# A change to a kernel

A Trainium2 kernel in Tile. Each change is traced through the code before it is run; then its result is given, and at the end why.

## The inputs

From the reference program:

~~~python
kernel_name = 'mk_flamingo_gated_d2_seqx_r4_74d05b'
~~~

The reference program's inputs, by name, type and shape:

~~~text
x: float32 [8, 256, 256]
ctx_512: float32 [8, 120, 128]
g_xattn: float32 [2]
g_ffn: float32 [2]
L0_xattn_Wq: float32 [256, 256]
L0_xattn_bq: float32 [256]
L0_xattn_Wk: float32 [128, 256]
L0_xattn_bk: float32 [256]
L0_xattn_Wv: float32 [128, 256]
L0_xattn_bv: float32 [256]
L0_ffn_gate_w: float32 [12, 256]
L0_ffn_expert_bias: float32 [12]
L0_ffn_w1: float32 [8, 512, 256]
L0_ffn_w2: float32 [8, 256, 512]
L1_xattn_Wq: float32 [256, 256]
L1_xattn_bq: float32 [256]
L1_xattn_Wk: float32 [128, 256]
L1_xattn_bk: float32 [256]
L1_xattn_Wv: float32 [128, 256]
L1_xattn_bv: float32 [256]
L1_xattn_Wo: float32 [256, 256]
L1_xattn_bo: float32 [256]
L1_ffn_weight: float32 [256, 256]
L1_ffn_bias: float32 [256]
~~~

## The kernel

This version passes the check below.

~~~python
import math
from contextlib import ExitStack
import concourse.bass as bass
import concourse.tile as tile
from concourse import bass_isa, mybir
from concourse.masks import make_identity
from concourse._compat import with_exitstack
F32 = mybir.dt.float32
BF16 = mybir.dt.bfloat16
I32 = mybir.dt.int32
AF = mybir.ActivationFunctionType
ALU = mybir.AluOpType
AX = mybir.AxisListType
P = 128
B, S, D = 8, 256, 256
SK, KD = 120, 128
DC = D // P
NT = 4
G = NT * P
NG = B * S // G
BG = G // S
TB = S // P
NE, NZ, DFF = 8, 4, 512
ET = NE + NZ
FC = DFF // P
H, DK = 16, 16
HC = P // DK
EPS = 1e-5
FP8_MAX = 448.0
@with_exitstack
def flamingo_gated(ctx: ExitStack, tc: tile.TileContext, a: dict, out: bass.AP):
    nc = tc.nc
    PSUM = bass.MemoryType.PSUM
    const = ctx.enter_context(tc.tile_pool(name="const", bufs=1))
    wts = ctx.enter_context(tc.tile_pool(name="wts", bufs=1))
    res = ctx.enter_context(tc.tile_pool(name="res", bufs=1))
    work = ctx.enter_context(tc.tile_pool(name="work", bufs=2))
    small = ctx.enter_context(tc.tile_pool(name="small", bufs=3))
    ps = ctx.enter_context(tc.tile_pool(name="ps", bufs=1, space=PSUM))
    first = ExitStack()
    att0 = first.enter_context(tc.tile_pool(name="att0", bufs=2))
    def big(name):
        return ps.tile([P, 2, 512], F32, tag="big", bufs=3, name=name)
    def one(name, shape=(P, 512), dtype=F32):
        return ps.tile(list(shape), dtype, tag="one", bufs=2, name=name)
    xs = []
    x_in = a["x"].rearrange("b s d -> (b s) d")
    for g in range(NG):
        xs.append(res.tile([P, NT, D], F32, name=f"x_{g}"))
    def load_x(g):
        nc.sync.dma_start(
            out=xs[g],
            in_=x_in[g * G : (g + 1) * G, :].rearrange("(c p) d -> p c d", p=P),
        )
    def load_rows(name, key, cols, pool=wts):
        n = a[key].shape[0] // P
        t = pool.tile([P, n, cols], F32, name=name, bufs=1)
        nc.sync.dma_start(out=t, in_=a[key].rearrange("(c p) e -> p c e", p=P))
        return t
    def load_col(name, key):
        t = const.tile([P, DC], F32, name=name)
        with nc.allow_non_contiguous_dma(reason="a bias of 256 words, once"):
            nc.gpsimd.dma_start(out=t, in_=a[key].rearrange("(c p) -> p c", p=P))
        return t
    def load_row(name, t, key):
        nc.gpsimd.dma_start(out=t, in_=a[key].partition_broadcast(t.shape[0]))
    load_x(0)
    ctxT = att0.tile([P, B * SK], F32, name="ctxT", bufs=1)
    nc.sync.dma_start(out=ctxT, in_=a["ctxT"])
    wk = att0.tile([P, 2, D], F32, name="wk", bufs=1)
    wv = att0.tile([P, 2, D], F32, name="wv", bufs=1)
    for i in range(2):
        nc.sync.dma_start(out=wk[:, i, :], in_=a[f"L{i}_xattn_Wk"])
        nc.sync.dma_start(out=wv[:, i, :], in_=a[f"L{i}_xattn_Wv"])
    wq0 = load_rows("wq0", "L0_xattn_Wq", D, att0)
    for g in range(1, NG):
        load_x(g)
    gate = load_rows("gate", "gate_wT", ET)
    w1, w2 = [], []
    for e in range(NE):
        t1 = wts.tile([P, DC, DFF], F32, name=f"w1_{e}")
        nc.sync.dma_start(out=t1, in_=a["w1T"][e].rearrange("(c p) f -> p c f", p=P))
        t2 = wts.tile([P, FC, D], F32, name=f"w2_{e}")
        nc.sync.dma_start(out=t2, in_=a["w2T"][e].rearrange("(c p) d -> p c d", p=P))
        w1.append(t1)
        w2.append(t2)
    wq1 = load_rows("wq1", "L1_xattn_Wq", D)
    wo1 = load_rows("wo1", "L1_xattn_Wo", D)
    wf = load_rows("wf", "ffn_wT", D)
    bq = [load_col(f"bq{i}", f"L{i}_xattn_bq") for i in range(2)]
    bk = [load_col(f"bk{i}", f"L{i}_xattn_bk") for i in range(2)]
    gt = const.tile([P, 4], F32, name="gt")
    load_row("gx", gt[:, 0:2], "g_xattn")
    load_row("gf", gt[:, 2:4], "g_ffn")
    bv = const.tile([SK, 2, D], F32, name="bv")
    for i in range(2):
        load_row("bv", bv[:, i, :], f"L{i}_xattn_bv")
    ebias = const.tile([P, ET], F32, name="ebias")
    load_row("ebias", ebias, "L0_ffn_expert_bias")
    bo = const.tile([P, D], F32, name="bo")
    load_row("bo", bo, "L1_xattn_bo")
    bf = const.tile([P, D], F32, name="bf")
    load_row("bf", bf, "L1_ffn_bias")
    ident = const.tile([P, P], F32, name="ident")
    make_identity(nc, ident)
    identb = const.tile([P, P], BF16, name="identb")
    nc.vector.tensor_copy(identb, ident)
    mhalf = const.tile([P, NT], F32, name="mhalf")
    nc.gpsimd.memset(mhalf, -0.5)
    hmask = const.tile([P, HC], F32, name="hmask")
    nc.gpsimd.memset(hmask, 1.0)
    nc.gpsimd.affine_select(
        out=hmask, in_=hmask, compare_op=ALU.is_ge, fill=0.0, base=0,
        pattern=[[-DK, HC]], channel_multiplier=1,
    )
    nc.gpsimd.affine_select(
        out=hmask, in_=hmask, compare_op=ALU.is_ge, fill=0.0, base=DK - 1,
        pattern=[[DK, HC]], channel_multiplier=-1,
    )
    place_i = const.tile([P, ET], I32, name="place_i")
    nc.gpsimd.iota(place_i, pattern=[[1, ET]], base=-ET, channel_multiplier=0)
    place = const.tile([P, ET], F32, name="place")
    nc.vector.tensor_copy(place, place_i)
    tg = const.tile([P, 4], F32, name="tg")
    nc.scalar.activation(tg, gt, AF.Tanh)
    g_x = [tg[:, 0:1], tg[:, 1:2]]
    g_f = [tg[:, 2:3], tg[:, 3:4]]
    kT = [
        pool.tile([P, DC, B * SK], F32, name=f"kT{i}", bufs=1)
        for i, pool in enumerate((att0, res))
    ]
    KN = B * SK // 2
    for i in range(2):
        for ec in range(DC):
            pk = big(f"pk_{i}_{ec}")
            for n in range(2):
                nc.tensor.matmul(
                    pk[:, n, :KN], wk[:, i, ec * P : (ec + 1) * P],
                    ctxT[:, n * KN : (n + 1) * KN], start=True, stop=True,
                )
            nc.vector.tensor_scalar(
                kT[i][:, ec, :].rearrange("p (n k) -> p n k", n=2), pk[:, :, :KN],
                bk[i][:, ec : ec + 1], None, ALU.add,
            )
    v0 = att0.tile([SK, B, D], F32, name="v0", bufs=1)
    v1 = res.tile([SK, B, H, DK + 1], F32, name="v1")
    nc.gpsimd.memset(v1[:, :, :, DK : DK + 1], 1.0)
    for b in range(B):
        pv = one(f"pv_{b}")
        nc.tensor.matmul(
            pv[:SK, :], ctxT[:, b * SK : (b + 1) * SK], wv.rearrange("p i e -> p (i e)"),
            start=True, stop=True,
        )
        nc.vector.tensor_tensor(v0[:, b, :], pv[:SK, :D], bv[:, 0, :], ALU.add)
        nc.vector.tensor_tensor(
            v1[:, b, :, 0:DK], pv[:SK, D:].rearrange("p (h k) -> p h k", h=H),
            bv[:, 1, :].rearrange("p (h k) -> p h k", h=H), ALU.add,
        )
    def layernorm(x, dst, name):
        st = small.tile([P, NT, 6], F32, tag="ln_st", name=f"st_{name}")
        mv = small.tile([P, NT, 2], F32, tag="ln_mv", name=f"mv_{name}")
        for c in range(NT):
            nc.vector.bn_stats(st[:, c, :], x[:, c, :])
            nc.vector.bn_aggr(mv[:, c, :], st[:, c, :])
        ve = small.tile([P, NT], F32, tag="ln_ve", name=f"ve_{name}")
        nc.vector.tensor_scalar(ve, mv[:, :, 1], EPS, None, ALU.add)
        rstd = small.tile([P, NT], F32, tag="ln_rs", name=f"rs_{name}")
        nc.gpsimd.tensor_tensor(rstd, ve, mhalf, ALU.pow)
        for c in range(NT):
            nc.vector.tensor_scalar(
                dst[:, c, :], x[:, c, :], mv[:, c, 0:1], rstd[:, c : c + 1],
                ALU.subtract, ALU.mult,
            )
    def transposed(src, dst, name):
        pt = big(f"pt_{name}")
        for dc in range(DC):
            for c in range(NT):
                nc.tensor.transpose(
                    pt[:, dc, c * P : (c + 1) * P], src[:, c, dc * P : (dc + 1) * P], ident
                )
        nc.scalar.copy(dst, pt)
    def queries(w, b, xT, name):
        pq = big(f"pq_{name}")
        qT = work.tile([P, DC, G], F32, tag="qT", name=f"qT_{name}", bufs=4)
        for ec in range(DC):
            for dc in range(DC):
                nc.tensor.matmul(
                    pq[:, ec, :], w[:, dc, ec * P : (ec + 1) * P], xT[:, dc, :],
                    start=(dc == 0), stop=(dc == DC - 1),
                )
            nc.scalar.activation(
                qT[:, ec, :], pq[:, ec, :], AF.Identity, bias=b[:, ec : ec + 1]
            )
        return qT
    def fp8_scale(most, name):
        al = small.tile([P, 1], F32, tag="q_all", name=f"al_{name}")
        nc.gpsimd.partition_all_reduce(al, most, P, bass_isa.ReduceOp.max)
        s = const.tile([P, 1], F32, name=f"s_{name}")
        nc.vector.tensor_scalar(al, al, 1e-12, None, ALU.max)
        nc.vector.reciprocal(s, al)
        nc.vector.tensor_scalar(s, s, FP8_MAX, FP8_MAX, ALU.mult, ALU.min)
        inv = const.tile([P, 1], F32, name=f"inv_{name}")
        nc.vector.reciprocal(inv, s)
        return s, inv
    def quantised(pool, src, s, dst, n, name):
        y = pool.tile([P, n], F32, tag="q_y", name=f"qy_{name}")
        m = pool.tile([P, n], F32, tag="q_m", name=f"qm_{name}")
        nc.vector.tensor_scalar(y, src, s, FP8_MAX, ALU.mult, ALU.min)
        nc.vector.tensor_scalar(
            m.bitcast(I32), y.bitcast(I32), 0x7F800000, None, ALU.bitwise_and
        )
        nc.vector.tensor_scalar(m, m, 2.0**-6, 1.5 * 2.0**20, ALU.max, ALU.mult)
        nc.vector.scalar_tensor_tensor(y, y, -FP8_MAX, m, ALU.max, ALU.add)
        nc.vector.tensor_tensor(dst, y, m, ALU.subtract)
    wmax = small.tile([P, 1], F32, tag="wmax", name="wmax")
    nc.vector.tensor_reduce(wmax, wf, AX.XY, ALU.max, apply_absolute_value=True)
    s_w, inv_w = fp8_scale(wmax, "w")
    wqT = const.tile([P, DC, D], BF16, name="wqT")
    quantised(
        att0, wf.rearrange("p c e -> p (c e)"), s_w, wqT.rearrange("p c e -> p (c e)"), DC * D, "w"
    )
    xnT2, gates = [], []
    def in_steps(parts):
        live, coming = [], list(parts)
        while live or coming:
            live = coming[:1] + live
            coming = coming[1:]
            live = [part for part in live if next(part, part) is not part]
    def attend0(g):
        x = xs[g]
        xn = work.tile([P, NT, D], F32, tag="xn", bufs=3, name=f"xn_{g}")
        layernorm(x, xn, f"a{g}")
        xT = work.tile([P, DC, G], F32, tag="xT", name=f"xT_{g}")
        transposed(xn, xT, f"a{g}")
        qT = queries(wq0, bq[0], xT, f"a{g}")
        sc = one(f"sc_{g}", (P, NT, SK))
        for c in range(NT):
            b = g * BG + c // TB
            for ec in range(DC):
                nc.tensor.matmul(
                    sc[:, c, :], qT[:, ec, c * P : (c + 1) * P],
                    kT[0][:, ec, b * SK : (b + 1) * SK],
                    start=(ec == 0), stop=(ec == DC - 1),
                )
        nmax = small.tile([P, NT], F32, tag="nmax", name=f"nmax_{g}")
        nc.vector.tensor_reduce(nmax, sc, AX.X, ALU.max, negate=True)
        es = att0.tile([P, NT, SK], F32, tag="es", name=f"es_{g}")
        ssum = small.tile([P, NT], F32, tag="ssum", name=f"ssum_{g}")
        for c in range(NT):
            nc.scalar.activation(
                es[:, c, :], sc[:, c, :], AF.Exp, bias=nmax[:, c : c + 1],
                accum_out=ssum[:, c : c + 1],
            )
        yield
        pe = one(f"pe_{g}", (SK, G))
        for c in range(NT):
            nc.tensor.transpose(pe[:, c * P : (c + 1) * P], es[:, c, :], ident)
        eT = att0.tile([SK, G], F32, tag="eT", name=f"eT_{g}")
        nc.vector.tensor_copy(eT, pe)
        po = big(f"po_{g}").rearrange("p n (c d) -> p (n c) d", d=D)
        for c in range(NT):
            nc.tensor.matmul(
                po[:, c, :], eT[:, c * P : (c + 1) * P], v0[:, g * BG + c // TB, :],
                start=True, stop=True,
            )
        rs = small.tile([P, NT], F32, tag="rs", name=f"rs_{g}")
        nc.vector.reciprocal(rs, ssum)
        nc.vector.tensor_scalar(rs, rs, g_x[0], None, ALU.mult)
        for c in range(NT):
            nc.vector.scalar_tensor_tensor(
                x[:, c, :], po[:, c, :], rs[:, c : c + 1], x[:, c, :], ALU.mult, ALU.add
            )
        xn = work.tile([P, NT, D], F32, tag="xn", bufs=3, name=f"xn2_{g}")
        layernorm(x, xn, f"b{g}")
        yield
        xT = res.tile([P, DC, G], F32, name=f"xnT2_{g}")
        transposed(xn, xT, f"b{g}")
        xnT2.append(xT)
        pl = one(f"pl_{g}", (P, NT, ET))
        for c in range(NT):
            for dc in range(DC):
                nc.tensor.matmul(
                    pl[:, c, :], xT[:, dc, c * P : (c + 1) * P], gate[:, dc, :],
                    start=(dc == 0), stop=(dc == DC - 1),
                )
        def t3(tag):
            return small.tile([P, NT, ET], F32, tag=tag, name=f"{tag}_{g}")
        def t2(tag):
            return small.tile([P, NT], F32, tag=tag, name=f"{tag}_{g}")
        def wide(t):
            return t.unsqueeze(2).to_broadcast([P, NT, ET])
        places = place.unsqueeze(1).to_broadcast([P, NT, ET])
        def first_max(lg, n):
            m, at = t2(f"m{n}"), t2(f"at{n}")
            eq, oh = t3(f"eq{n}"), t3(f"oh{n}")
            nc.vector.tensor_reduce(m, lg, AX.X, ALU.max)
            nc.vector.tensor_tensor(eq, lg, wide(m), ALU.is_equal)
            nc.vector.tensor_tensor(eq, eq, places, ALU.mult)
            nc.vector.tensor_reduce(at, eq, AX.X, ALU.min)
            nc.vector.tensor_tensor(oh, places, wide(at), ALU.is_equal)
            return m, oh
        lg = t3("lg")
        nc.vector.tensor_tensor(
            lg, pl, ebias.unsqueeze(1).to_broadcast([P, NT, ET]), ALU.add
        )
        m1, oh1 = first_max(lg, 1)
        lg2 = t3("lg2")
        nc.vector.scalar_tensor_tensor(lg2, oh1, -3.0e38, lg, ALU.mult, ALU.add)
        m2, oh2 = first_max(lg2, 2)
        ed, wa, wb = t2("ed"), t2("wa"), t2("wb")
        nc.vector.tensor_tensor(ed, m2, m1, ALU.subtract)
        nc.scalar.activation(ed, ed, AF.Exp)
        nc.vector.tensor_scalar(wa, ed, 1.0, None, ALU.add)
        nc.vector.reciprocal(wa, wa)
        nc.vector.tensor_scalar(wa, wa, g_f[0], None, ALU.mult)
        nc.vector.tensor_tensor(wb, ed, wa, ALU.mult)
        wt = res.tile([P, NT, ET], F32, name=f"wt_{g}")
        nc.vector.tensor_tensor(wt, oh1, wide(wa), ALU.mult)
        nc.vector.tensor_tensor(oh2, oh2, wide(wb), ALU.mult)
        nc.vector.tensor_tensor(wt, wt, oh2, ALU.add)
        wz = t2("wz")
        nc.vector.tensor_reduce(wz, wt[:, :, NE:], AX.X, ALU.add)
        gates.append(wt)
        for c in range(NT):
            nc.vector.scalar_tensor_tensor(
                x[:, c, :], xn[:, c, :], wz[:, c : c + 1], x[:, c, :], ALU.mult, ALU.add
            )
    in_steps([attend0(g) for g in range(NG)])
    first.close()
    def hidden(g, e):
        halves = []
        for f2 in range(FC // 2):
            ph = big(f"ph_{g}_{e}_{f2}")
            for j in range(2):
                f = 2 * f2 + j
                for dc in range(DC):
                    nc.tensor.matmul(
                        ph[:, j, :], w1[e][:, dc, f * P : (f + 1) * P], xnT2[g][:, dc, :],
                        start=(dc == 0), stop=(dc == DC - 1),
                    )
            hT = work.tile([P, 2, G], F32, tag="qT", name=f"hT_{g}_{e}_{f2}", bufs=4)
            nc.scalar.activation(hT, ph, AF.Silu)
            halves.append(hT)
        return halves
    def experts_out(g, e, hT):
        x = xs[g]
        for c in range(NT):
            py = one(f"py_{g}_{e}_{c}", (P, D))
            for f in range(FC):
                nc.tensor.matmul(
                    py, hT[f // 2][:, f % 2, c * P : (c + 1) * P], w2[e][:, f, :],
                    start=(f == 0), stop=(f == FC - 1),
                )
            nc.vector.scalar_tensor_tensor(
                x[:, c, :], py, gates[g][:, c, e : e + 1], x[:, c, :], ALU.mult, ALU.add
            )
    second = ExitStack()
    att1 = second.enter_context(tc.tile_pool(name="att1", bufs=2))
    amax = const.tile([P, NG], F32, name="amax")
    xn4 = []
    def attend1(g):
        x = xs[g]
        xn = work.tile([P, NT, D], F32, tag="xn", bufs=3, name=f"xn3_{g}")
        layernorm(x, xn, f"c{g}")
        xT = work.tile([P, DC, G], F32, tag="xT", name=f"xT3_{g}")
        transposed(xn, xT, f"c{g}")
        qT = queries(wq1, bq[1], xT, f"c{g}")
        kbd = {}
        for b in range(g * BG, (g + 1) * BG):
            t = att1.tile([P, DC, HC, SK], F32, tag="kbd", name=f"kbd_{b}")
            for ec in range(DC):
                nc.gpsimd.tensor_tensor(
                    t[:, ec, :, :],
                    kT[1][:, ec, b * SK : (b + 1) * SK].unsqueeze(1).to_broadcast([P, HC, SK]),
                    hmask.unsqueeze(2).to_broadcast([P, HC, SK]), ALU.mult,
                )
            kbd[b] = t
        cat = att1.tile([P, NT, D], F32, tag="cat", name=f"cat_{g}")
        def weights(c, ec):
            b = g * BG + c // TB
            sc = big(f"s3_{g}_{c}_{ec}")
            keys = kbd[b][:, ec, :, :].rearrange("p (n h) k -> p n (h k)", n=2)
            for n in range(2):
                nc.tensor.matmul(
                    sc[:, n, : HC // 2 * SK], qT[:, ec, c * P : (c + 1) * P], keys[:, n, :],
                    start=True, stop=True,
                )
            sv = sc[:, :, : HC // 2 * SK].rearrange("p n (h k) -> p n h k", k=SK)
            mx = small.tile([P, 2, HC // 2], F32, tag="mx", name=f"mx_{g}_{c}_{ec}")
            nc.vector.tensor_reduce(mx, sv, AX.X, ALU.max)
            es = att1.tile([P, HC, SK], F32, tag="es3", name=f"es3_{g}_{c}_{ec}")
            nc.vector.tensor_tensor(
                es.rearrange("p (n h) k -> p n h k", n=2), sv,
                mx.unsqueeze(3).to_broadcast([P, 2, HC // 2, SK]), ALU.subtract,
            )
            nc.scalar.activation(es, es, AF.Exp, scale=1.0 / math.sqrt(DK))
            return c, ec, es
        def turned(c, ec, es):
            pe = big(f"pe3_{g}_{c}_{ec}").rearrange("p n (h t) -> p (n h) t", t=P)
            for h in range(HC):
                nc.tensor.transpose(pe[:SK, h, :], es[:, h, :], ident)
            eT = att1.tile([SK, HC, P], F32, tag="eT3", name=f"eT3_{g}_{c}_{ec}")
            nc.scalar.copy(eT, pe[:SK])
            return c, ec, eT
        def values(c, ec, eT):
            b = g * BG + c // TB
            pa = one(f"pa_{g}_{c}_{ec}", (P, HC, DK + 1))
            for h in range(HC):
                nc.tensor.matmul(
                    pa[:, h, :], eT[:, h, :], v1[:, b, ec * HC + h, :], start=True, stop=True
                )
            rd = small.tile([P, HC], F32, tag="rd", name=f"rd_{g}_{c}_{ec}")
            nc.vector.reciprocal(rd, pa[:, :, DK])
            nc.vector.tensor_tensor(
                cat[:, c, ec * P : (ec + 1) * P].rearrange("p (h k) -> p h k", h=HC),
                pa[:, :, 0:DK], rd.unsqueeze(2).to_broadcast([P, HC, DK]), ALU.mult,
            )
        yield
        units = [(c, ec) for c in range(NT) for ec in range(DC)]
        weighed, across = [], []
        for n in range(len(units) + 2):
            if n < len(units):
                weighed.append(weights(*units[n]))
            if across:
                values(*across.pop(0))
            if 1 <= n <= len(units):
                across.append(turned(*weighed.pop(0)))
            yield
        cT = work.tile([P, DC, G], F32, tag="xT", name=f"cT_{g}")
        transposed(cat, cT, f"d{g}")
        po = big(f"po3_{g}").rearrange("p n (c d) -> p (n c) d", d=D)
        for c in range(NT):
            for dc in range(DC):
                nc.tensor.matmul(
                    po[:, c, :], cT[:, dc, c * P : (c + 1) * P], wo1[:, dc, :],
                    start=(dc == 0), stop=(dc == DC - 1),
                )
        nc.vector.tensor_tensor(
            cat, po, bo.unsqueeze(1).to_broadcast([P, NT, D]), ALU.add
        )
        nc.vector.scalar_tensor_tensor(x, cat, g_x[1], x, ALU.mult, ALU.add)
        xn4.append(xnT2[g].rearrange("p a (b d) -> p (a b) d", d=D))
        layernorm(x, xn4[g], f"d{g}")
        nc.vector.tensor_reduce(
            amax[:, g : g + 1], xn4[g], AX.XY, ALU.max, apply_absolute_value=True
        )
    waiting, beside = None, iter(())
    for g in range(NG):
        for e in range(NE):
            hT = hidden(g, e)
            if waiting:
                experts_out(*waiting)
                if waiting[0] != g:
                    beside = attend1(waiting[0])
            waiting = (g, e, hT)
            for _ in range(2):
                next(beside, None)
    experts_out(*waiting)
    in_steps([attend1(NG - 1)])
    second.close()
    ffn = ctx.enter_context(tc.tile_pool(name="ffn", bufs=2))
    xmax = small.tile([P, 1], F32, tag="xmax", name="xmax")
    nc.vector.tensor_reduce(xmax, amax, AX.X, ALU.max)
    s_x, inv_x = fp8_scale(xmax, "x")
    back = const.tile([P, 1], F32, name="back")
    nc.vector.tensor_tensor(back, inv_x, inv_w, ALU.mult)
    out_rows = out.rearrange("b s d -> (b s) d")
    for g in range(NG):
        xq = ffn.tile([P, NT, D], BF16, tag="xq", name=f"xq_{g}")
        quantised(
            ffn, xn4[g].rearrange("p c d -> p (c d)"), s_x, xq.rearrange("p c d -> p (c d)"),
            NT * D, f"x{g}",
        )
        pt = one(f"pt4_{g}", (P, DC, G), BF16)
        for dc in range(DC):
            for c in range(NT):
                nc.tensor.transpose(
                    pt[:, dc, c * P : (c + 1) * P], xq[:, c, dc * P : (dc + 1) * P], identb
                )
        xqT = ffn.tile([P, DC, G], BF16, tag="xqT", name=f"xqT_{g}")
        nc.scalar.copy(xqT, pt)
        pf = big(f"pf_{g}").rearrange("p n (c d) -> p (n c) d", d=D)
        for c in range(NT):
            for dc in range(DC):
                nc.tensor.matmul(
                    pf[:, c, :], xqT[:, dc, c * P : (c + 1) * P], wqT[:, dc, :],
                    start=(dc == 0), stop=(dc == DC - 1),
                )
        yb = ffn.tile([P, NT, D], BF16, tag="yb", name=f"yb_{g}")
        nc.vector.scalar_tensor_tensor(
            yb, pf, back, bf.unsqueeze(1).to_broadcast([P, NT, D]), ALU.mult, ALU.add
        )
        ot = work.tile([P, NT, D], F32, tag="xn", bufs=3, name=f"ot_{g}")
        nc.vector.scalar_tensor_tensor(ot, yb, g_f[1], xs[g], ALU.mult, ALU.add)
        nc.sync.dma_start(
            out=out_rows[g * G : (g + 1) * G, :].rearrange("(c p) d -> p c d", p=P), in_=ot
        )
_SAME = [
    "x", "g_xattn", "g_ffn",
    "L0_xattn_Wq", "L0_xattn_bq", "L0_xattn_Wk", "L0_xattn_bk", "L0_xattn_Wv", "L0_xattn_bv",
    "L0_ffn_expert_bias",
    "L1_xattn_Wq", "L1_xattn_bq", "L1_xattn_Wk", "L1_xattn_bk", "L1_xattn_Wv", "L1_xattn_bv",
    "L1_xattn_Wo", "L1_xattn_bo", "L1_ffn_bias",
]
def kernel(**inputs):
    import numpy as np
    import concourse.bacc as bacc
    from concourse.bass_utils import run_bass_kernel_spmd as run
    given = {n: np.asarray(v) for n, v in inputs.items()}
    arrays = {n: given[n] for n in _SAME}
    arrays["ctxT"] = given["ctx_512"].reshape(B * SK, KD).T
    arrays["gate_wT"] = given["L0_ffn_gate_w"].T
    arrays["w1T"] = given["L0_ffn_w1"].transpose(0, 2, 1)
    arrays["w2T"] = given["L0_ffn_w2"].transpose(0, 2, 1)
    arrays["ffn_wT"] = given["L1_ffn_weight"].T
    arrays = {f"in_{n}": np.ascontiguousarray(v) for n, v in arrays.items()}
    nc = bacc.Bacc("TRN2", target_bir_lowering=False, num_devices=1)
    aps = {
        n[3:]: nc.dram_tensor(n, v.shape, mybir.dt.from_np(v.dtype), kind="ExternalInput").ap()
        for n, v in arrays.items()
    }
    out = nc.dram_tensor("out", (B, S, D), F32, kind="ExternalOutput").ap()
    with tile.TileContext(nc) as tc:
        flamingo_gated(tc, aps, out)
    r = run(nc, [arrays], core_ids=[0])
    return r.results[0]["out"]
~~~

## The check

Each version is built for the chip and then run in the instruction-level simulator with its race detector on. The run must end, and the outputs must be finite and agree with the reference within bounds. A version can fail by a data race, a semaphore race, a deadlock, NaN or inf, wrong values, a read of memory that it has not written, or a refusal by the build. The simulator fills memory that was never written with NaN and refuses most reads of bytes that still belong to an earlier tile. Tile gives a tile its slot at its first write; tiles of one tag take their slots in the order in which the code first writes them, while other ready work may be reordered; a deadlock over slots is found when the kernel is built.

## Change 1, to the kernel above

~~~diff
--- before.py
+++ after.py
@@ -27,6 +27,10 @@
 HC = P // DK
 EPS = 1e-5
 FP8_MAX = 448.0
+T = B * S
+ROOM = T
+NB = (2 * T + NE * (P - 1)) // P
+FAR = 1 << 15
 @with_exitstack
 def flamingo_gated(ctx: ExitStack, tc: tile.TileContext, a: dict, out: bass.AP):
     nc = tc.nc
@@ -34,11 +38,17 @@
     const = ctx.enter_context(tc.tile_pool(name="const", bufs=1))
     wts = ctx.enter_context(tc.tile_pool(name="wts", bufs=1))
     res = ctx.enter_context(tc.tile_pool(name="res", bufs=1))
+    moe = ExitStack()
+    wexp = moe.enter_context(tc.tile_pool(name="wexp", bufs=1, side="right"))
     work = ctx.enter_context(tc.tile_pool(name="work", bufs=2))
     small = ctx.enter_context(tc.tile_pool(name="small", bufs=3))
-    ps = ctx.enter_context(tc.tile_pool(name="ps", bufs=1, space=PSUM))
+    first_ps = ExitStack()
+    ps = first_ps.enter_context(tc.tile_pool(name="ps", bufs=1, space=PSUM))
     first = ExitStack()
     att0 = first.enter_context(tc.tile_pool(name="att0", bufs=2))
+    dram = ctx.enter_context(tc.tile_pool(name="dram", bufs=1, space=bass.MemoryType.DRAM))
+    rows = dram.tile([NE * ROOM, D], I32, name="rows")
+    made = dram.tile([NB * P + T, D], F32, name="made")
     def big(name):
         return ps.tile([P, 2, 512], F32, tag="big", bufs=3, name=name)
     def one(name, shape=(P, 512), dtype=F32):
@@ -76,14 +86,17 @@
     for g in range(1, NG):
         load_x(g)
     gate = load_rows("gate", "gate_wT", ET)
-    w1, w2 = [], []
+    w1 = wexp.tile([P, NE, DC * DFF], F32, name="w1")
+    w2 = wexp.tile([P, NE, FC * D], F32, name="w2")
     for e in range(NE):
-        t1 = wts.tile([P, DC, DFF], F32, name=f"w1_{e}")
-        nc.sync.dma_start(out=t1, in_=a["w1T"][e].rearrange("(c p) f -> p c f", p=P))
-        t2 = wts.tile([P, FC, D], F32, name=f"w2_{e}")
-        nc.sync.dma_start(out=t2, in_=a["w2T"][e].rearrange("(c p) d -> p c d", p=P))
-        w1.append(t1)
-        w2.append(t2)
+        nc.sync.dma_start(
+            out=w1[:, e, :].rearrange("p (c f) -> p c f", c=DC),
+            in_=a["w1T"][e].rearrange("(c p) f -> p c f", p=P),
+        )
+        nc.sync.dma_start(
+            out=w2[:, e, :].rearrange("p (c d) -> p c d", c=FC),
+            in_=a["w2T"][e].rearrange("(c p) d -> p c d", p=P),
+        )
     wq1 = load_rows("wq1", "L1_xattn_Wq", D)
     wo1 = load_rows("wo1", "L1_xattn_Wo", D)
     wf = load_rows("wf", "ffn_wT", D)
@@ -121,6 +134,39 @@
     nc.gpsimd.iota(place_i, pattern=[[1, ET]], base=-ET, channel_multiplier=0)
     place = const.tile([P, ET], F32, name="place")
     nc.vector.tensor_copy(place, place_i)
+    def counted(name, shape, *patterns):
+        t = const.tile([P, *shape], F32, name=name)
+        ti = const.tile([P, *shape], I32, name=f"{name}_i")
+        for part, pattern, base, by in patterns:
+            nc.gpsimd.iota(ti[..., part], pattern=pattern, base=base, channel_multiplier=by)
+        nc.vector.tensor_copy(t, ti)
+        return t
+    where = counted(
+        "where", (T // P, ET),
+        (slice(0, NE), [[0, T // P], [ROOM, NE]], 0, 0),
+        (slice(NE, ET), [[P, T // P], [0, NZ]], FAR + NB * P, 1),
+    )
+    room = counted("room", (NE,), (slice(0, NE), [[ROOM, NE]], 0, 0))
+    block = counted("block", (NB,), (slice(0, NB), [[1, NB]], 0, 0))
+    block_row = counted("block_row", (NB,), (slice(0, NB), [[P, NB]], 0, 1))
+    before_f = const.tile([P, P], F32, name="before_f")
+    nc.gpsimd.memset(before_f, 1.0)
+    nc.gpsimd.affine_select(
+        out=before_f, in_=before_f, compare_op=ALU.is_ge, fill=0.0, base=-1,
+        pattern=[[1, P]], channel_multiplier=-1,
+    )
+    before = const.tile([P, P], BF16, name="before")
+    nc.vector.tensor_copy(before, before_f)
+    every = const.tile([P, P], BF16, name="every")
+    nc.gpsimd.memset(every, 1.0)
+    earlier = const.tile([P, NE, NE], F32, name="earlier")
+    nc.gpsimd.memset(earlier, 1.0)
+    nc.gpsimd.affine_select(
+        out=earlier, in_=earlier, compare_op=ALU.is_ge, fill=0.0, base=-1,
+        pattern=[[1, NE], [-1, NE]], channel_multiplier=0,
+    )
+    chosen = const.tile([P, T // P + 1, NE], BF16, name="chosen")
+    nc.gpsimd.memset(chosen[:, 0, :], 0.0)
     tg = const.tile([P, 4], F32, name="tg")
     nc.scalar.activation(tg, gt, AF.Tanh)
     g_x = [tg[:, 0:1], tg[:, 1:2]]
@@ -219,7 +265,7 @@
     quantised(
         att0, wf.rearrange("p c e -> p (c e)"), s_w, wqT.rearrange("p c e -> p (c e)"), DC * D, "w"
     )
-    xnT2, gates = [], []
+    picks, spots, shares = [], [], []
     def in_steps(parts):
         live, coming = [], list(parts)
         while live or coming:
@@ -273,9 +319,8 @@
         xn = work.tile([P, NT, D], F32, tag="xn", bufs=3, name=f"xn2_{g}")
         layernorm(x, xn, f"b{g}")
         yield
-        xT = res.tile([P, DC, G], F32, name=f"xnT2_{g}")
+        xT = work.tile([P, DC, G], F32, tag="xT", name=f"xnT2_{g}")
         transposed(xn, xT, f"b{g}")
-        xnT2.append(xT)
         pl = one(f"pl_{g}", (P, NT, ET))
         for c in range(NT):
             for dc in range(DC):
@@ -290,9 +335,10 @@
         def wide(t):
             return t.unsqueeze(2).to_broadcast([P, NT, ET])
         places = place.unsqueeze(1).to_broadcast([P, NT, ET])
+        pick = res.tile([P, NT, 2, ET], F32, name=f"pick_{g}")
         def first_max(lg, n):
             m, at = t2(f"m{n}"), t2(f"at{n}")
-            eq, oh = t3(f"eq{n}"), t3(f"oh{n}")
+            eq, oh = t3(f"eq{n}"), pick[:, :, n - 1, :]
             nc.vector.tensor_reduce(m, lg, AX.X, ALU.max)
             nc.vector.tensor_tensor(eq, lg, wide(m), ALU.is_equal)
             nc.vector.tensor_tensor(eq, eq, places, ALU.mult)
@@ -307,59 +353,194 @@
         lg2 = t3("lg2")
         nc.vector.scalar_tensor_tensor(lg2, oh1, -3.0e38, lg, ALU.mult, ALU.add)
         m2, oh2 = first_max(lg2, 2)
-        ed, wa, wb = t2("ed"), t2("wa"), t2("wb")
+        share = res.tile([P, NT, 2], F32, name=f"share_{g}")
+        ed, wa, wb = t2("ed"), share[:, :, 0], share[:, :, 1]
         nc.vector.tensor_tensor(ed, m2, m1, ALU.subtract)
         nc.scalar.activation(ed, ed, AF.Exp)
         nc.vector.tensor_scalar(wa, ed, 1.0, None, ALU.add)
         nc.vector.reciprocal(wa, wa)
         nc.vector.tensor_scalar(wa, wa, g_f[0], None, ALU.mult)
         nc.vector.tensor_tensor(wb, ed, wa, ALU.mult)
-        wt = res.tile([P, NT, ET], F32, name=f"wt_{g}")
-        nc.vector.tensor_tensor(wt, oh1, wide(wa), ALU.mult)
-        nc.vector.tensor_tensor(oh2, oh2, wide(wb), ALU.mult)
-        nc.vector.tensor_tensor(wt, wt, oh2, ALU.add)
-        wz = t2("wz")
-        nc.vector.tensor_reduce(wz, wt[:, :, NE:], AX.X, ALU.add)
-        gates.append(wt)
-        for c in range(NT):
-            nc.vector.scalar_tensor_tensor(
-                x[:, c, :], xn[:, c, :], wz[:, c : c + 1], x[:, c, :], ALU.mult, ALU.add
-            )
+        both = small.tile([P, NT, NE], BF16, tag="both", name=f"both_{g}")
+        nc.vector.tensor_tensor(both, oh1[:, :, :NE], oh2[:, :, :NE], ALU.add)
+        for c in range(NT):
+            i = g * NT + c
+            nc.vector.tensor_tensor(chosen[:, i + 1, :], chosen[:, i, :], both[:, c, :], ALU.add)
+        pr = one(f"pr_{g}", (P, NT, NE))
+        nc.tensor.matmul(pr, before, both, start=True, stop=False)
+        nc.tensor.matmul(pr, every, chosen[:, g * NT : (g + 1) * NT, :], start=False, stop=True)
+        at = where[:, g * NT : (g + 1) * NT, :]
+        nc.vector.tensor_tensor(at[:, :, :NE], at[:, :, :NE], pr, ALU.add)
+        spot = res.tile([P, NT, 2], F32, name=f"spot_{g}")
+        for k in range(2):
+            mine = t3("mine")
+            nc.vector.tensor_tensor(mine, pick[:, :, k, :], at, ALU.mult)
+            nc.vector.tensor_reduce(spot[:, :, k], mine, AX.X, ALU.add)
+        to = res.tile([P, NT, 2], I32, name=f"to_{g}")
+        nc.vector.tensor_copy(to, spot)
+        for c in range(NT):
+            for k in range(2):
+                ins = nc.gpsimd.indirect_dma_start(
+                    out=rows, out_offset=bass.IndirectOffsetOnAxis(ap=to[:, c, k : k + 1], axis=0),
+                    in_=xn[:, c, :].bitcast(I32), in_offset=None, bounds_check=NE * ROOM - 1, oob_is_err=False,
+                ).ins
+                tc.declare_no_dep(ins, group="rows", reason="each row is one pick's")
+                tc.add_to_no_dep_group("rows", ins)
+        first_row = NB * P + g * G
+        nc.sync.dma_start(
+            out=made[first_row : first_row + G, :].rearrange("(c p) d -> p c d", p=P), in_=xn
+        )
+        picks.append(pick)
+        spots.append(spot)
+        shares.append(share)
     in_steps([attend0(g) for g in range(NG)])
     first.close()
-    def hidden(g, e):
-        halves = []
-        for f2 in range(FC // 2):
-            ph = big(f"ph_{g}_{e}_{f2}")
-            for j in range(2):
-                f = 2 * f2 + j
-                for dc in range(DC):
-                    nc.tensor.matmul(
-                        ph[:, j, :], w1[e][:, dc, f * P : (f + 1) * P], xnT2[g][:, dc, :],
-                        start=(dc == 0), stop=(dc == DC - 1),
-                    )
-            hT = work.tile([P, 2, G], F32, tag="qT", name=f"hT_{g}_{e}_{f2}", bufs=4)
-            nc.scalar.activation(hT, ph, AF.Silu)
-            halves.append(hT)
-        return halves
-    def experts_out(g, e, hT):
-        x = xs[g]
-        for c in range(NT):
-            py = one(f"py_{g}_{e}_{c}", (P, D))
-            for f in range(FC):
-                nc.tensor.matmul(
-                    py, hT[f // 2][:, f % 2, c * P : (c + 1) * P], w2[e][:, f, :],
-                    start=(f == 0), stop=(f == FC - 1),
-                )
-            nc.vector.scalar_tensor_tensor(
-                x[:, c, :], py, gates[g][:, c, e : e + 1], x[:, c, :], ALU.mult, ALU.add
-            )
+    ex = moe.enter_context(tc.tile_pool(name="ex", bufs=2, side="right"))
+    def row_of(name, n=NE, dtype=F32):
+        return const.tile([P, n], dtype, name=name)
+    pc = one("pc", (P, NE))
+    nc.tensor.matmul(pc, every, chosen[:, T // P, :], start=True, stop=True)
+    count = row_of("count")
+    nc.vector.tensor_copy(count, pc)
+    filled_i = row_of("filled_i", dtype=I32)
+    nc.vector.tensor_scalar(filled_i, count, float(P - 1), None, ALU.add)
+    nc.vector.tensor_scalar(filled_i, filled_i, 7, None, ALU.arith_shift_right)
+    filled = row_of("filled")
+    nc.vector.tensor_copy(filled, filled_i)
+    start = row_of("start")
+    pairs = const.tile([P, NE, NE], F32, name="pairs")
+    nc.vector.tensor_tensor(
+        pairs, earlier, filled.unsqueeze(1).to_broadcast([P, NE, NE]), ALU.mult
+    )
+    nc.vector.tensor_reduce(start, pairs, AX.X, ALU.add)
+    end = row_of("end")
+    nc.vector.tensor_tensor(end, start, filled, ALU.add)
+    ahead, reach = row_of("ahead"), row_of("reach")
+    nc.vector.scalar_tensor_tensor(ahead, start, -float(P), room, ALU.mult, ALU.add)
+    nc.vector.scalar_tensor_tensor(reach, start, float(P), count, ALU.mult, ALU.add)
+    def of_blocks(name):
+        return const.tile([P, NB, NE], F32, name=name)
+    def experts(t):
+        return t.unsqueeze(1).to_broadcast([P, NB, NE])
+    block_e = block.unsqueeze(2).to_broadcast([P, NB, NE])
+    past, its, tmp = of_blocks("past"), of_blocks("its"), of_blocks("tmp")
+    nc.vector.tensor_tensor(past, block_e, experts(end), ALU.is_ge)
+    which = row_of("which", NB)
+    nc.vector.tensor_reduce(which, past, AX.X, ALU.add)
+    which_i = row_of("which_i", NB, I32)
+    nc.vector.tensor_scalar(which_i, which, float(NE - 1), None, ALU.min)
+    nc.vector.tensor_tensor(its, block_e, experts(start), ALU.is_ge)
+    nc.vector.tensor_tensor(its, its, past, ALU.subtract)
+    source, until = row_of("source", NB), row_of("until", NB)
+    nc.vector.tensor_tensor(tmp, its, experts(ahead), ALU.mult)
+    nc.vector.tensor_reduce(source, tmp, AX.X, ALU.add)
+    nc.vector.tensor_tensor(tmp, its, experts(reach), ALU.mult)
+    nc.vector.tensor_reduce(until, tmp, AX.X, ALU.add)
+    nc.vector.tensor_tensor(until, until, block_row, ALU.is_gt)
+    nc.vector.tensor_tensor(source, source, block_row, ALU.add)
+    nc.vector.tensor_scalar(source, source, float(FAR), None, ALU.add)
+    from_i = row_of("from_i", NB, I32)
+    nc.vector.scalar_tensor_tensor(from_i, until, -float(FAR), source, ALU.mult, ALU.add)
+    shift = row_of("shift", ET)
+    nc.vector.memset(shift[:, NE:], -float(FAR))
+    nc.vector.scalar_tensor_tensor(shift[:, :NE], start, float(P), room, ALU.mult, ALU.subtract)
+    backs = []
+    for g in range(NG):
+        moved = small.tile([P, NT, 2, ET], F32, tag="moved", name=f"moved_{g}")
+        nc.vector.tensor_tensor(
+            moved, picks[g], shift.unsqueeze(1).unsqueeze(1).to_broadcast([P, NT, 2, ET]), ALU.mult
+        )
+        by = small.tile([P, NT, 2], F32, tag="by", name=f"by_{g}")
+        nc.vector.tensor_reduce(by, moved, AX.X, ALU.add)
+        back_i = res.tile([P, NT, 2], I32, name=f"back_{g}")
+        nc.vector.tensor_tensor(back_i, by, spots[g], ALU.add)
+        backs.append(back_i)
+    NX = 4
+    xb = [ex.tile([P, D], F32, name=f"xb_{i}", bufs=1) for i in range(NX)]
+    for t in xb:
+        nc.vector.memset(t, 0.0)
+    def fetch(j):
+        nc.gpsimd.indirect_dma_start(
+            out=xb[j % NX].bitcast(I32), out_offset=None, in_=rows,
+            in_offset=bass.IndirectOffsetOnAxis(ap=from_i[:, j : j + 1], axis=0),
+            bounds_check=NE * ROOM - 1, oob_is_err=False,
+        )
+    def bank(name, tag, shape=(P, 512)):
+        return pe_.tile(list(shape), F32, tag=tag, name=name)
+    first_ps.close()
+    pe_ = moe.enter_context(tc.tile_pool(name="moe_ps", bufs=2, space=PSUM))
+    xbT, hid, hidT = {}, {}, {}
+    def turn_x(j):
+        pt = bank(f"bx_{j}", "bx", (P, DC, P))
+        for dc in range(DC):
+            nc.tensor.transpose(pt[:, dc, :], xb[j % NX][:, dc * P : (dc + 1) * P], ident)
+        xbT[j] = ex.tile([P, DC, P], F32, tag="xbT", name=f"xbT_{j}")
+        nc.vector.tensor_copy(xbT[j], pt)
+    def hidden(j):
+        e = nc.tensor.value_load(which_i[0:1, j : j + 1], min_val=0, max_val=NE - 1)
+        ph = bank(f"bh_{j}", "bh", (P, DFF))
+        for dc in range(DC):
+            nc.tensor.matmul(
+                ph, xbT[j][:, dc, :],
+                w1[:, bass.ds(e, 1), dc * DFF : (dc + 1) * DFF].rearrange("p o f -> p (o f)"),
+                start=(dc == 0), stop=(dc == DC - 1),
+            )
+        hid[j] = ex.tile([P, DFF], F32, tag="hid", name=f"hid_{j}")
+        nc.scalar.activation(hid[j], ph, AF.Silu)
+        return e
+    def turn_h(j):
+        pt = bank(f"bt_{j}", "bt", (P, FC, P))
+        for f in range(FC):
+            nc.tensor.transpose(pt[:, f, :], hid[j][:, f * P : (f + 1) * P], ident)
+        hidT[j] = ex.tile([P, FC, P], F32, tag="hidT", name=f"hidT_{j}")
+        nc.vector.tensor_copy(hidT[j], pt)
+    def result(j, e):
+        py = bank(f"by_{j}", "by", (P, D))
+        for f in range(FC):
+            nc.tensor.matmul(
+                py, hidT[j][:, f, :],
+                w2[:, bass.ds(e, 1), f * D : (f + 1) * D].rearrange("p o d -> p (o d)"),
+                start=(f == 0), stop=(f == FC - 1),
+            )
+        yb = ex.tile([P, D], F32, tag="yb", name=f"yb_{j}", bufs=3)
+        nc.scalar.copy(yb, py)
+        nc.sync.dma_start(out=made[j * P : (j + 1) * P, :], in_=yb)
+    regs = {}
+    with tc.manual_schedule(engines={mybir.EngineType.PE}):
+        for j in range(NX):
+            fetch(j)
+        turn_x(0)
+        for j in range(NB + 1):
+            if j >= 1:
+                turn_h(j - 1)
+            if j < NB:
+                regs[j] = hidden(j)
+            if j + 1 < NB:
+                turn_x(j + 1)
+            if j + NX < NB:
+                fetch(j + NX)
+            if j >= 1:
+                result(j - 1, regs[j - 1])
+    moe.close()
+    ps = ctx.enter_context(tc.tile_pool(name="ps", bufs=1, space=PSUM))
+    late = ctx.enter_context(tc.tile_pool(name="late", bufs=1))
     second = ExitStack()
     att1 = second.enter_context(tc.tile_pool(name="att1", bufs=2))
     amax = const.tile([P, NG], F32, name="amax")
     xn4 = []
     def attend1(g):
         x = xs[g]
+        for c in range(NT):
+            for k in range(2):
+                y = att1.tile([P, D], F32, tag="y", name=f"y_{g}_{c}_{k}", bufs=8)
+                nc.gpsimd.indirect_dma_start(
+                    out=y, out_offset=None, in_=made,
+                    in_offset=bass.IndirectOffsetOnAxis(ap=backs[g][:, c, k : k + 1], axis=0),
+                    bounds_check=NB * P + T - 1, oob_is_err=False,
+                )
+                nc.vector.scalar_tensor_tensor(
+                    x[:, c, :], y, shares[g][:, c, k : k + 1], x[:, c, :], ALU.mult, ALU.add
+                )
         xn = work.tile([P, NT, D], F32, tag="xn", bufs=3, name=f"xn3_{g}")
         layernorm(x, xn, f"c{g}")
         xT = work.tile([P, DC, G], F32, tag="xT", name=f"xT3_{g}")
@@ -367,7 +548,7 @@
         qT = queries(wq1, bq[1], xT, f"c{g}")
         kbd = {}
         for b in range(g * BG, (g + 1) * BG):
-            t = att1.tile([P, DC, HC, SK], F32, tag="kbd", name=f"kbd_{b}")
+            t = att1.tile([P, DC, HC, SK], F32, tag="kbd", name=f"kbd_{b}", bufs=4)
             for ec in range(DC):
                 nc.gpsimd.tensor_tensor(
                     t[:, ec, :, :],
@@ -439,24 +620,20 @@
             cat, po, bo.unsqueeze(1).to_broadcast([P, NT, D]), ALU.add
         )
         nc.vector.scalar_tensor_tensor(x, cat, g_x[1], x, ALU.mult, ALU.add)
-        xn4.append(xnT2[g].rearrange("p a (b d) -> p (a b) d", d=D))
+        xn4.append(late.tile([P, NT, D], F32, name=f"xn4_{g}"))
         layernorm(x, xn4[g], f"d{g}")
         nc.vector.tensor_reduce(
             amax[:, g : g + 1], xn4[g], AX.XY, ALU.max, apply_absolute_value=True
         )
-    waiting, beside = None, iter(())
+    parts = [attend1(g) for g in range(NG)]
+    next(parts[0])
     for g in range(NG):
-        for e in range(NE):
-            hT = hidden(g, e)
-            if waiting:
-                experts_out(*waiting)
-                if waiting[0] != g:
-                    beside = attend1(waiting[0])
-            waiting = (g, e, hT)
-            for _ in range(2):
-                next(beside, None)
-    experts_out(*waiting)
-    in_steps([attend1(NG - 1)])
+        for n in range(6):
+            next(parts[g])
+        if g + 1 < NG:
+            next(parts[g + 1])
+        for _ in parts[g]:
+            pass
     second.close()
     ffn = ctx.enter_context(tc.tile_pool(name="ffn", bufs=2))
     xmax = small.tile([P, 1], F32, tag="xmax", name="xmax")
~~~

### Trace

1. Hunks in order.
 - Constants: T=2048, ROOM=2048, NB=39, FAR=32768.
 - Pools: `wexp` on the right side, `ps` under `first_ps`, and DRAM tiles `rows` [16384,256] I32 and `made` [7040,256] F32.
 - Weights: one `w1` and one `w2` tile, with an expert axis.
 - Tables: `where`, `room`, `block`, `block_row`, `before`, `every`, `earlier`, `chosen`.
 - `attend0`: `xnT2` moves to tag "xT"; one-hots go to `pick`; ranks go through bank `pr`; scatter goes to `rows` and a plain store to `made`.
 - Between phases: block tables, `backs`, four `xb` buffers, pool `moe_ps`, and a 39-block loop with a register-selected expert.
 - `attend1`: gathers from `made`, kbd with bufs=4, `xn4` in `late`, and a new driving loop.

2. Is NB enough? The sum of ceil(c_e/128) is at most floor((4096+8*127)/128) = floor(5112/128) = 39. `made` has 39*128+2048 = 7040 rows. Both suffice.

3. Rank of a pick. `before_f` keeps 1 where -1-p+i >= 0, that is p < i. `matmul(pr, before, both)` therefore gives at row i the count over p < i. The second matmul adds column sums of `chosen[:, g*NT+c]`, the running total of earlier tiles. For g=0,c=0 that slot is the memset zero; c=1 reads slot 1 = both[:,0]; the last, g=3,c=3, reads slot 15, and slot 16 holds all. BF16 holds integers up to 16 exactly. Both matmuls cover the same 32 columns, the first with start=True, so the has_written bits (the Trainium skill, PSUM page) make the second add everywhere. The groups' last stages are traced in order 0..3, so slot 4g exists before its use.

4. Destination. For an expert pick, spot = 2048e + rank, at most 16383. For a zero expert it is 32768+4992+128i+p, above `NE * ROOM - 1`, so the scatter drops it. All are below 2^24, exact in the fp32 ALU. Are indices repeated inside one scatter? The DMA page says only one duplicate lands. Ranks differ for tokens of one expert, and `oh2` cannot repeat `oh1` because lg2 lowers that entry by 3e38. No duplicate lands in bounds.

5. Block table. `earlier[i,j]` is 1 for j < i, so `start` is the exclusive sum of `filled` = (count+127)>>7. With counts 500 and 530: filled 4 and 5, start 0 and 4. For j=0, `its` picks e=0, source = p, and until holds as 500 > p. For j=3, rows p < 116 are valid. For j=4, ahead = 2048-512, and source = 2048+p. For j=38 past every end, its=0, until=0, and from_i = 32768+4992-128+p, out of bounds. `which` is capped at 7. The index table is consistent.

6. Does a gather read rows never written? Valid rows have in-expert rank below count, and each such rank was scattered. Invalid rows exceed `bounds_check` and keep the previous `xb` contents, which `memset(t, 0.0)` made finite for the first four. Later trips leave old finite token rows. Garbage rows stay in their own output row, and `backs` never names them: no NaN path opens.

7. Way back. shift = 128*start-2048e gives 128*start+rank; for zero experts -FAR gives 4992+128i+p, where `made[first_row:...]` stored `xn` with (c p) order, i=4g+c. The last index is 7039, equal to the bound. Every `y` row is overwritten, so its missing memset is harmless. The weights carry g_f[0], as before; wb = ed*wa. The old zero-expert term is replaced by the same product.

8. Expert products. xbT is [d, token], w1 is [d, 512], ph is [token, 512], one 2 KiB bank. w1's free axis is (c f), sliced dc*512. hid is transposed in four chunks into 512 columns; w2's axis is (c d), sliced f*256. Bias was absent before too. The stationary start is partition 0 everywhere.

9. PE order and slots. turn_x(0), hidden(0), turn_x(1), fetch(4), then turn_h(0), hidden(1), turn_x(2), result(0). xbT_2 needs xbT_0, whose last reader hidden(0) is earlier. hid_2 comes in hidden(2), after turn_h(0). hidT_2 comes in turn_h(2), after result(0). Middle trip j=20: fetch(24) overwrites xb[0], read by turn_x(20) in trip 19, which was traced earlier, so the wait exists. At j=39 only turn_h(38) and result(38) run. No backward wait appears.

10. PSUM: four tags times two bufs, each padded to one bank, is 8 banks, after `first_ps.close()`; `pc` is traced before it. After `moe.close()` the rebinding of `ps` is seen by the closures; 3*2+2 = 8 banks.

11. SBUF. Phase one loses 16384+768 and gains about 9 KiB const, 2 KiB res and about 1 KiB small: a net fall. The MoE phase holds wexp 65536 + ex 17408 + about 100 KiB on the left, near 181 KiB. Late phase: att1 62976 and late 16384 with about 100 KiB, near 178 KiB. These clear 208 KiB by more than 5 KiB.

12. Scatter ordering. The 32 scatters are declared free of order among themselves by `declare_no_dep` in group "rows"; step 4 shows disjoint rows. Do fetches still wait for all 32? `fetch` is not placed in the group, so its read of `rows` stays tracked against each writer. How the group's writers are recorded is not printed. The stores to `made` and the later gathers carry no exemption.

13. `attend0` slots. Tag "xn": xn_0, xn_1, xn2_0, xn_2, xn2_1; xn_2 takes xn_0's slot, xn2_1 takes xn_1's, and xn2_0 is held until its DMAs finish. Tag "xT" tiles each end at their own products. No cycle forms.

14. `attend1` loop. The first step writes kbd 0,1; after six steps the next part writes kbd 2,3 in the other two slots; kbd 4,5 wait for group 0's last reads of kbd 0,1, traced before. Eight `y` tiles have direct readers. cT_g follows xT3_{g+1}, already consumed by its queries. qT has two live of four.

15. Operand rules. DVE ops with `pr` or `pc` have one PSUM input. The GpSimd additions touch only SBUF and DRAM. `moved` has three free dims, as the existing `es` subtraction does. Reductions write F32. The shift runs on I32 with an integer immediate. `which_i` is written before `value_load` reads it and is bounded 0..7.

16. Weighing: no fault is established. The riskiest access is the gather from `rows` after exempted scatters; it closes on `fetch` lying outside the group and on `from_i` exceeding the bound for unwritten rows. The forecast is a pass, with residual doubt on how the exemption is recorded.

Verdict before the run: it passes the check (chance of passing: 77 in 100).

### Result

The version passed the check. It also gave the right result on a Trainium2 chip.

## Why change 1 passed

A near version deadlocked:

~~~text
DeadlockException: Deadlock detected!
Tile kbd_2_2715 (needed by I-2716, InstTensorTensor from kernel.py::555) is waiting for a slot of tag 'kbd' of pool 'att1' (bufs=2); all of that tag's slots are held by kbd_0_2630, kbd_1_2633.
If the tiles on a line above must be live at the same time, raise bufs= for their tag or give some of them another tag.
  line 694, in kernel: with tile.TileContext(nc) as tc:
~~~

From that version to this one:

~~~diff
--- before.py
+++ after.py
@@ -48,5 +48,5 @@
     att0 = first.enter_context(tc.tile_pool(name="att0", bufs=2))
     dram = ctx.enter_context(tc.tile_pool(name="dram", bufs=1, space=bass.MemoryType.DRAM))
-    rows = dram.tile([NE * ROOM, D], F32, name="rows")
+    rows = dram.tile([NE * ROOM, D], I32, name="rows")
     made = dram.tile([NB * P + T, D], F32, name="made")
     def big(name):
@@ -383,5 +383,5 @@
                 ins = nc.gpsimd.indirect_dma_start(
                     out=rows, out_offset=bass.IndirectOffsetOnAxis(ap=to[:, c, k : k + 1], axis=0),
-                    in_=xn[:, c, :], in_offset=None, bounds_check=NE * ROOM - 1, oob_is_err=False,
+                    in_=xn[:, c, :].bitcast(I32), in_offset=None, bounds_check=NE * ROOM - 1, oob_is_err=False,
                 ).ins
                 tc.declare_no_dep(ins, group="rows", reason="each row is one pick's")
@@ -462,5 +462,5 @@
     def fetch(j):
         nc.gpsimd.indirect_dma_start(
-            out=xb[j % NX], out_offset=None, in_=rows,
+            out=xb[j % NX].bitcast(I32), out_offset=None, in_=rows,
             in_offset=bass.IndirectOffsetOnAxis(ap=from_i[:, j : j + 1], axis=0),
             bounds_check=NE * ROOM - 1, oob_is_err=False,
@@ -518,6 +518,4 @@
             if j + 1 < NB:
                 turn_x(j + 1)
-                if j + 1 + NX - 1 < NB and j + NX >= NX:
-                    pass
             if j + NX < NB:
                 fetch(j + NX)
@@ -551,5 +549,5 @@
         kbd = {}
         for b in range(g * BG, (g + 1) * BG):
-            t = att1.tile([P, DC, HC, SK], F32, tag="kbd", name=f"kbd_{b}")
+            t = att1.tile([P, DC, HC, SK], F32, tag="kbd", name=f"kbd_{b}", bufs=4)
             for ec in range(DC):
                 nc.gpsimd.tensor_tensor(
@@ -628,5 +626,13 @@
             amax[:, g : g + 1], xn4[g], AX.XY, ALU.max, apply_absolute_value=True
         )
-    in_steps([attend1(g) for g in range(NG)])
+    parts = [attend1(g) for g in range(NG)]
+    next(parts[0])
+    for g in range(NG):
+        for n in range(6):
+            next(parts[g])
+        if g + 1 < NG:
+            next(parts[g + 1])
+        for _ in parts[g]:
+            pass
     second.close()
     ffn = ctx.enter_context(tc.tile_pool(name="ffn", bufs=2))
~~~

The weak place is tag `kbd` in `attend1`, where each group writes two tiles before its first `yield`.

In the near version `in_steps([attend1(g) for g in range(NG)])` puts the newest part first in each round. Group 1 therefore writes kbd_2 and kbd_3 before group 0 has run any `weights`. With bufs=2, kbd_0 and kbd_1 hold both slots, as the message says. The rest of the cycle is likely, since the message names only the tag and its holders. Group 1's first `weights` is traced ahead of group 0's second. It takes its "big" and "es3" tiles first and needs kbd_2, so group 0's remaining reads of kbd_0 queue behind it.

In the passing version group 0 runs `range(6)` steps, then group 1's first step writes kbd_2 and kbd_3 into two free slots of `bufs=4`. `for _ in parts[g]` then finishes group 0 before group 1 reaches any `weights`. kbd_4 and kbd_5 come only in the next trip, when every reader of kbd_0 and kbd_1 is already traced.

The deciding rule comes from the code and the stated slot order: a slot's release must not depend on work queued behind the tile waiting for it. `bufs=4` alone under `in_steps`, and the new loop alone with bufs=2, were not run.

The trace in hindsight. Step 14 decided it: kbd 0 and 1, then 2 and 3 "in the other two slots", then 4 and 5 after group 0's last reads of 0 and 1. It did not follow "es3" and "big", through which the near version likely locked. The recounts agree: 39 blocks, 7040 rows, `ex` 17408 bytes, `att1` 62976 bytes, 8 PSUM banks in both phases. Step 12 rested on how the exempted writers of `rows` are recorded, which is not printed. The pass shows no race reported between those scatters and `fetch` in the simulator, and the separate chip run gave the right result.

To carry over. When generator parts that share pool tags are interleaved, list the first writes of each tag in traced order. Check that each waiting tile's tag has a slot whose holder's last use does not depend on work queued behind the waiting tile, including through the other shared tags.
